# A change to a kernel

A Trainium2 kernel in raw Bass. Each change is traced through the code before it is run; then its result is given, and at the end why.

## The inputs

From the reference program:

~~~python
kernel_name = 'mk_gnn_preln_d2_gnn_r32_714f70'
~~~

The reference program's inputs, by name, type and shape:

~~~text
x: float32 [3125, 128]
src: int32 [53125]
dst: int32 [53125]
L0_gnn_W_in: float32 [128, 128]
L0_gnn_b_in: float32 [128]
L0_gnn_W1: float32 [128, 256]
L0_gnn_b1: float32 [256]
L0_gnn_W2: float32 [256, 128]
L0_gnn_b2: float32 [128]
L0_gnn_clearance: float32 [1]
L1_gnn_W1: float32 [128, 128]
L1_gnn_b1: float32 [128]
L1_gnn_W2: float32 [128, 128]
L1_gnn_b2: float32 [128]
~~~

## The kernel

This version passes the check below. Parts that the changes do not touch are left out, as marked.

~~~python
from contextlib import ExitStack
import concourse.bass as bass
from concourse import mybir
F32 = mybir.dt.float32
F16 = mybir.dt.float16
I32 = mybir.dt.int32
ALU = mybir.AluOpType
ACT = mybir.ActivationFunctionType
AX = mybir.AxisListType
NODES = 3125
P = 128
FULL = NODES // P
LAST = NODES - FULL * P
TILES = FULL + 1
SHORT = TILES - 1
STACK = 64
EDGES = 53125
FEAT = 128
HID = 256
STEPS = 12
DT = 0.5
EPS = 1e-5
GROUP_TILES = 4
GROUPS = [(0, 4), (4, 4), (8, 4), (12, 4), (16, 4), (21, 4), (20, 1)]
NG = len(GROUPS)
TAIL = NG - 1
SPANS = [(k0 * P, min(nt * P, NODES - k0 * P)) for k0, nt in GROUPS]
K_ORDER = [(k, g) for g, (k0, nt) in enumerate(GROUPS[:TAIL]) for k in range(k0, k0 + nt) if k != SHORT]
K_ORDER += [(SHORT, TAIL - 1), (GROUPS[TAIL][0], TAIL)]
HEAD = 2 * GROUP_TILES
LAST_HEAD = GROUP_TILES
WIN = 5
WINDOWS = NODES // WIN
WQ = 125
WCOLS = WINDOWS // WQ
WROW = TILES * WIN
SLOTS = 128
CHUNK = EDGES // WQ
BANK_WIN = 4
BANKS = 3
BATCH = BANKS * BANK_WIN
BATCHES = WINDOWS // BATCH
RUN = 2
EVERY = 4
TURN_AT = [2 + EVERY * g for g in range(NG)]
PROD_AT = [b + EVERY // 2 for b in TURN_AT]
LO_AT = [b + 4 for b in PROD_AT]
ENTRY_BATCHES = (LO_AT[-1] + 2) // 2 * 2
PACK = 4096
LANES = 32
BLOCK = NODES // 5
HALVES = [(0, 313), (313, BLOCK - 313)]
SUB = 5
TURNS = CHUNK // SUB
OPEN = 1
SCRATCH = TILES * FEAT + 512 + 128 + 1024 + 256 + 512
SPLIT_TOP = 14
LN_SCALE = 2.0**11
ROW_BOUND = 12.0
def gnn_kernel(nc, x, src, dst, W_in, b_in, W1, b1, W2, b2, clearance, G1, gb1, G2, gb2, out):
    ctx = ExitStack()
    with ctx:
        def sb(name, shape, dt):
            return ctx.enter_context(nc.sbuf_tensor(name, shape, dt))
        def sem(name):
            return ctx.enter_context(nc.semaphore(name))
        rdeg_dram = nc.dram_tensor("rdeg_scratch", (NODES,), F32).ap()
        dinv_dram = nc.dram_tensor("dinv_scratch", (NODES,), F32).ap()
        deg_dram = nc.dram_tensor("deg_scratch", (NODES,), F32).ap()
        packed_dram = nc.dram_tensor("packed_scratch", (EDGES,), I32).ap()
        x2_dram = nc.dram_tensor("x2_scratch", (NODES, FEAT), F32).ap()
        rest_dram = nc.dram_tensor("rest_scratch", (TILES, P, NODES), F16).ap()
# ... lines 73 to 76 left out
        lo = sb("lo", [P, TILES, FEAT], F16)
        w_in = sb("w_in", [FEAT, FEAT], F32)
        w1 = sb("w1", [FEAT, HID], F32)
        w2 = sb("w2", [FEAT, 2, FEAT], F32)
        wg = sb("wg", [FEAT, 2, FEAT], F32)
        bias = sb("bias", [P, 4, FEAT], F32)
        b1c = sb("b1c", [FEAT, 2], F32)
        ident = sb("ident", [P, P], F32)
        rest_tile = sb("rest_tile", [P, GROUP_TILES * P], F16)
        cols = sb("cols", [128, 300], F32)
        flag = sb("flag", [1, 1], I32)
        scratch = sb("scratch", [128, SCRATCH], F32)
        at = [0]
        def col(n):
            at[0] += n
            return cols[:, at[0] - n:at[0]]
        decay = col(1)
        keep = col(1)
        now_keep = col(1)
        first_scale = col(1)
        deg_sum = col(1)
        ones_col = col(1)
# ... lines 99 to 112 left out
        root = col(TILES)
        dinv = col(TILES)
        assert at[0] <= 300
        spare = cols[:, at[0] - 4 * TILES:at[0]]
        stats2 = spare[:, 0:12 * 6].rearrange("p (k s) -> p k s", s=6)
        guess = spare[:, 12 * 6:12 * 6 + TILES]
        row = scratch[:, 0:NODES]
        xload = scratch[:, 0:TILES * FEAT].rearrange("p (k f) -> p k f", f=FEAT)
        o = TILES * FEAT
        agg = [scratch[:, o:o + 512], scratch[:, o + 512:o + 640]]
        o += 640
        hid = [scratch[:, o:o + 1024].rearrange("p (h n) -> p h n", h=2),
               scratch[:, o + 1024:o + 1280].rearrange("p (h n) -> p h n", h=2)]
        squares = scratch[:, o:o + 2 * FEAT].rearrange("p (i f) -> p i f", i=2)
        ones_all = scratch[:, o + 2 * FEAT:o + 3 * FEAT]
        o += 1280
        act_out = scratch[:, o:o + 512]
        stats = scratch[:, o:o + TILES * 6].rearrange("p (k s) -> p k s", s=6)
        ones_row = scratch[0:1, o - 256:o - 128]
        assert o + 512 == SCRATCH
        half = scratch[:, :].bitcast(F16)
        nl, nr = 128 * BATCH, WROW * BATCH
        count_l = half[:, 0:128 * RUN].rearrange("p (i w) -> p i w", w=RUN)
        o = 128 * RUN
        count_r = half[:, o:o + WROW * RUN].rearrange("p (i w) -> p i w", w=RUN)
        o += WROW * RUN
        Lb, Rb = [], []
        for _ in range(2):
            Lb.append(half[:, o:o + nl].rearrange("p (b i w) -> p b i w", b=BATCH // RUN, w=RUN))
            Rb.append(half[:, o + nl:o + nl + nr].rearrange("p (b i w) -> p b i w", b=BATCH // RUN, w=RUN))
            o += nl + nr
        key_l = half[:, o:o + WINDOWS]
        key_r = half[:, o + 626:o + 626 + WINDOWS]
        o += 1252
        assert o <= SCRATCH * 2
        late = adj_flat[:, 0:(TILES - 1) * NODES].bitcast(F32).rearrange("p (r c) -> p r c", c=NODES)
        yT = [late[:, 4 * i:4 * i + 4, 1302:1302 + P] for i in range(2)]
        o = 0
        e_dst = scratch[0:WQ, o:o + CHUNK]
        e_src = scratch[0:WQ, o + CHUNK:o + 2 * CHUNK]
        o += 2 * CHUNK
        e_sk = scratch[0:WQ, o:o + CHUNK]
        e_raw = scratch[0:WQ, o + CHUNK:o + 2 * CHUNK]
        o += 2 * CHUNK
        h = 2 * o
        c625 = half[0:WQ, h:h + BLOCK]
        h += BLOCK + 1
        gL = half[0:WQ, h:h + SUB * 128].rearrange("p (c i) -> p c i", c=SUB)
        h += SUB * 128
        gR = half[0:WQ, h:h + SUB * BLOCK].rearrange("p (c i) -> p c i", c=SUB)
        h += SUB * BLOCK + 1
        g_one = half[0:WQ, h:h + 128]
        g_zero = half[0:WQ, h + 128:h + 256]
        h += 256
        g_rest = half[:, h:h + BLOCK]
        h += BLOCK + 1
        g_deg = scratch[0:1, h // 2:h // 2 + BLOCK]
        assert h // 2 + BLOCK <= SCRATCH
        room = adj_flat[0:WQ, :].bitcast(F32)
        roomi = adj_flat[0:WQ, :].bitcast(I32)
        o = [0]
        def place(n, like=room):
            o[0] += n
            return like[:, o[0] - n:o[0]]
        e_in_d = place(CHUNK + 1, roomi)
        e_in_s = place(CHUNK, roomi)
# ... lines 179 to 195 left out
        lane_i = place(WINDOWS, talli)
        row_i = place(WINDOWS, talli)
        ones16 = place(1, tall).bitcast(F16)
        o[0] += o[0] % 2
        steps16 = place((WIN + 1) * (WINDOWS + 1) // 2, tall).bitcast(F16)[:, 0:(WIN + 1) * WINDOWS].rearrange(
            "p (d q) -> p d q", d=WIN + 1)
        assert o[0] <= TILES * NODES // 2
        ps = ctx.enter_context(nc.psum_tensor("ps", [128, 8, 512], F32))
        ps_agg = [ps[:, 0, :], ps[:, 1, :], ps[:, 2, :]]
        ps_hid = [ps[:, 3, :], ps[:, 4, :]]
        ps_hid_tail = [ps[:, 7, 0:P], ps[:, 7, P:2 * P]]
        ps_out = [ps[:, 5, :], ps[:, 6, :]]
        s_x = [sem(f"x_loaded{g}") for g in range(NG)]
        s_w = sem("weights_loaded")
        s_dst = sem("destinations_loaded")
        s_src = sem("sources_loaded")
        s_decay = sem("clearance_loaded")
        s_b_in = sem("entry_weights_loaded")
        s_const = sem("search_constants_made")
        s_ident = sem("identity_made")
        s_counts = sem("one_hot_counts_made")
        s_here = sem("chunk_choices_ready")
        s_packed = sem("packed_edges_ready")
        s_packed_out = sem("packed_edges_stored")
        s_chunk = sem("chunk_rows_ready")
        s_start = sem("window_starts_ready")
        s_wedges = [sem(f"window_edges_loaded{g}") for g in range(WCOLS)]
        s_keys = sem("window_edges_based")
        s_keysT = sem("window_edges_transposed")
        s_edge = sem("slot_edges_ready")
        s_bits = sem("slot_fields_ready")
        s_steps = sem("destination_steps_ready")
        s_counted = sem("destination_steps_summed")
        s_ln = sem("norm_factors_ready")
        s_deg = sem("degrees_counted")
        s_degsum = sem("degrees_summed")
        s_flag = sem("flag_ready")
# ... lines 233 to 241 left out
        s_yTc = sem("entry_columns_copied")
        s_e = sem("entry_products_ready")
        s_v = sem("vector_chain")
        s_kc = sem("window_keys_copied")
# ... lines 246 to 299 left out
        def rows(t, dram, g):
            k0, nt = GROUPS[g]
            k1 = min(k0 + nt, FULL)
            pairs = [(t[:, k0:k1, :], dram[k0 * P:k1 * P, :].rearrange("(k p) f -> p k f", p=P))]
            if k0 + nt == TILES:
                pairs.append((t[0:LAST, SHORT, :], dram[FULL * P:NODES, :]))
            return pairs
        def parts(g):
            return 2 if sum(GROUPS[g]) == TILES else 1
        def tiles_of(t, g):
            k0, nt = GROUPS[g]
            return t[:, k0:k0 + nt, :].rearrange("p k f -> p (k f)")
        def window_layout(a):
            return a.rearrange("(g q d) -> q g d", g=WCOLS, q=WQ)
        @block.sync
        def _(sp):
# ... lines 316 to 336 left out
            with sp.If(missed != 0):
# ... lines 338 to 349 left out
                sp.wait_ge(g_degs, 16 * (5 + OPEN))
                sp.dma_start(rest_dram[SHORT, STACK:P, :], rest_dram[SHORT, 0:STACK, :]).then_inc(g_pair, 16)
                sp.dma_start(deg[0:WQ, :].rearrange("p (g d) -> p g d", g=WCOLS), window_layout(deg_dram)
                             ).then_inc(g_degl, 16)
# ... lines 354 to 360 left out
            sp.wait_ge(s_last[2], 1)
            sp.dma_start(adj[STACK:P, SHORT, :], adj[0:STACK, SHORT, :]).then_inc(s_pair, 16)
            sp.dma_start(row, rdeg_dram.rearrange("(a n) -> a n", a=1).broadcast_to((128, NODES))
                         ).then_inc(s_norms_in, 16)
            with nc.allow_non_contiguous_dma("a column of one float per node"):
# ... lines 366 to 369 left out
            for g in range(NG + 2):
# ... lines 371 to 374 left out
                if g >= 2:
# ... lines 376 to 378 left out
                    for sbuf, dram in rows(state, x2_dram, b):
                        sp.dma_start(dram, sbuf).then_inc(s_x2o[b], 16)
                    sp.dma_start(row[:, c0:c0 + n], dinv_dram[c0:c0 + n].rearrange("(a n) -> a n", a=1).broadcast_to((128, n))
                                 ).then_inc(s_dinv[b], 16)
            for g in range(NG):
                sp.wait_ge(c_lo[1], g + 1)
                for sbuf, dram in rows(state, x2_dram, g):
                    sp.dma_start(sbuf, dram).then_inc(s_x2i[g], 16)
            for g in range(NG):
                sp.wait_ge(c_use[1], g + 1)
                for sbuf, dram in rows(state, out, g):
                    sp.dma_start(dram, sbuf).then_inc(s_res, 16)
            sp.wait_ge(s_res, 16 * (NG + 1))
        @block.gpsimd
        def _(pool):
            big = dict(allow_small_or_imprecise_dtypes=True)
            nc.gpsimd.memset(e_in_d[:, CHUNK:CHUNK + 1], 1 << 20)
            nc.gpsimd.memset(state[:, SHORT, :], 0.0).then_inc(s_pad, 1)
            nc.gpsimd.iota(thresholds, pattern=[[WIN, WINDOWS]], base=0, channel_multiplier=0, **big)
            nc.gpsimd.iota(chunk_d[:, CHUNK + 1:CHUNK + 2], pattern=[[0, 1]], base=0, channel_multiplier=CHUNK, **big)
            nc.gpsimd.iota(wfirst, pattern=[[WQ * WIN, WCOLS]], base=0, channel_multiplier=WIN, **big).then_inc(s_const, 1)
            nc.gpsimd.memset(ident[:, :], 0.0).then_inc(s_ident, 1)
            pool.wait_ge(s_ident, 1)
            nc.gpsimd.memset(ones16, 1.0)
            nc.gpsimd.memset(ones_col, 1.0)
            nc.gpsimd.memset(ones_row, 1.0)
            nc.gpsimd.affine_select(out=ident[:, :], in_=ident[:, :], compare_op=ALU.not_equal, fill=1.0,
                                    base=0, pattern=[[-1, P]], channel_multiplier=1).then_inc(s_ident, 1)
            nc.gpsimd.memset(lo[:, SHORT, :], 0.0)
            nc.gpsimd.memset(dinv_col[:, SHORT:TILES], 0.0)
            nc.gpsimd.iota(count_l, pattern=[[1, 128], [0, RUN]], base=0, channel_multiplier=0, **big)
            nc.gpsimd.iota(count_r.rearrange("p (k d) w -> p k d w", d=WIN), pattern=[[1, TILES], [LANES, WIN], [0, RUN]],
                           base=1, channel_multiplier=0, **big).then_inc(s_counts, 1)
            pool.wait_ge(s_packed_out, 32)
            for g in range(WCOLS):
                pool.wait_ge(s_start, g + 1)
                nc.gpsimd.indirect_dma_start(
                    wedge_i[:, g, :], None, packed_dram.rearrange("(n o) -> n o", o=1),
                    bass.IndirectOffsetOnAxis(ap=start_i[:, g:g + 1], axis=0)).then_inc(s_wedges[g], 16)
            pool.wait_ge(s_ln, 1)
            for g, (k0, nt) in enumerate(GROUPS):
                for k in range(k0, k0 + nt):
                    last = nc.gpsimd.tensor_scalar(state[:, k, :], state[:, k, :], ln_a[:, k:k + 1], ln_b[:, k:k + 1],
                                                   ALU.mult, ALU.add)
                last.then_inc(s_y, 1)
            pool.wait_ge(s_flag, 1)
            missed = pool.value_load(flag[0:1, 0:1], min_val=0, max_val=1)
            with pool.If(missed != 0):
                pool.wait_ge(s_last[2], 1)
                nc.gpsimd.iota(c625, pattern=[[1, BLOCK]], base=0, channel_multiplier=0, **big).then_inc(g_count, 1)
                pool.wait_ge(g_pair, 16)
                def stream_rest(turn, g):
                    c0, n = SPANS[g]
                    with pool.Fori(0, TILES) as k:
                        pool.wait_ge(s_restu, (turn * NG + g) * TILES + k + OPEN)
                        pool.dma_start(rest_tile[:, 0:n],
                                       rest_dram[bass.ds(k, 1), :, c0:c0 + n].rearrange("k p d -> p (k d)")
                                       ).then_inc(s_rest[g], 16)
                with pool.Fori(0, STEPS + 2) as t:
                    for g in range(NG):
                        stream_rest(t, g)
        @block.tensor
        def _(pe):
            for done in (*s_mm, g_done, s_restu, s_hid, s_out):
                pe.sem_inc(done, OPEN)
            pe.wait_ge(s_here, 1)
            for g in range(WCOLS):
                nc.tensor.matmul(ps[0:WQ, g, 0:CHUNK + 2], here[:, g * WQ:(g + 1) * WQ], chunk_d, start=True, stop=True
                                 ).then_inc(s_chunk, 1)
            pe.wait_ge(s_ident, 2)
            for g in range(WCOLS):
                pe.wait_ge(s_keys, g + 1)
                nc.tensor.transpose(ps[:, g, 0:WQ], wedge[:, g, :], ident[0:WQ, 0:WQ]).then_inc(s_keysT, 1)
            pe.wait_ge(s_steps, 1)
            for g in range(WCOLS):
                for d in range(WIN + 1):
                    mm = nc.tensor.matmul(ps[0:WQ, 6, g * (WIN + 1) + d:g * (WIN + 1) + d + 1],
                                          steps16[:, d, g * WQ:(g + 1) * WQ], ones16[:, 0:1], start=True, stop=True)
            mm.then_inc(s_counted, 1)
            def degree_total():
                pe.wait_ge(s_deg, 1)
                nc.tensor.matmul(ps[0:1, 6, 64:65], deg_sum[0:WQ, :], ones_col[0:WQ, :], start=True, stop=True
                                 ).then_inc(s_degsum, 1)
            def entry_transpose(g):
                k0, nt = GROUPS[g]
                pe.wait_ge(s_y, g + 1)
                if g == 0:
                    pe.wait_ge(s_flag, 1)
                else:
                    pe.wait_ge(s_yTc, g)
                for i in range(nt):
                    mm = nc.tensor.transpose(ps[:, 6, i * P:(i + 1) * P], state[:, k0 + i, :], ident[:, :])
                mm.then_inc(s_yT, 1)
            def entry_product(g):
                k0, nt = GROUPS[g]
                pe.wait_ge(s_b_in, 32)
                pe.wait_ge(s_yTc, g + 1)
                if g >= 1:
                    pe.wait_ge(s_upd, g)
                nc.tensor.matmul(ps[:, 7, 0:nt * FEAT], ones_row, bias[0:1, 0:1, :].broadcast_to((1, nt, FEAT)),
                                 start=True, stop=False)
                for i in range(nt):
                    mm = nc.tensor.matmul(ps[:, 7, i * FEAT:(i + 1) * FEAT], yT[g % 2][:, i, :], w_in[:, :],
                                          start=False, stop=(i == nt - 1))
                mm.then_inc(s_e, 1)
            def window(buf, w, bank, place):
                b, i_ = w // RUN, w % RUN
                target = bank[:, 0:BANK_WIN * WROW].rearrange("p (k c) -> p k c", k=TILES)
                return nc.tensor.matmul(target[:, :, place * WIN:(place + 1) * WIN], Lb[buf][:, b, :, i_],
                                        Rb[buf][:, b, :, i_].rearrange("p (k d) -> p k d", d=WIN),
                                        start=True, stop=True)
            def multiply(u, i):
                pe.wait_ge(s_lr[u], i + 1)
                pe.wait_ge(s_ev[u], i + OPEN)
                for w in range(BATCH):
                    mm = window(u, w, ps[:, 3 * u + w // BANK_WIN, :], w % BANK_WIN)
                mm.then_inc(s_mm[u], 1)
            for b in range(ENTRY_BATCHES):
                multiply(b % 2, b // 2)
                if b == 1:
                    degree_total()
                if b in TURN_AT:
                    entry_transpose(TURN_AT.index(b))
                if b in PROD_AT:
                    entry_product(PROD_AT.index(b))
            with pe.Fori(ENTRY_BATCHES // 2, BATCHES // 2) as i:
                for u in range(2):
                    multiply(u, i)
            pe.wait_ge(s_last[0], 1)
            window(0, 0, ps[:, 6, :], 0).then_inc(s_last[1], 1)
            missed = pe.value_load(flag[0:1, 0:1], min_val=0, max_val=1)
            with pe.If(missed != 0):
                pe.wait_ge(s_last[2], 1)
                pe.wait_ge(g_conv, 1)
                def tile_sum(j, number, left):
                    first = (j * (TILES + 1) + number) * TURNS
                    pe.wait_ge(g_ready, first + 1)
                    for b, (c0, n) in enumerate(HALVES):
                        nc.tensor.matmul(ps[:, b, 0:n], g_zero, c625[:, c0:c0 + n], start=True, stop=False)
                    with pe.Fori(0, TURNS) as c:
                        pe.wait_ge(g_ready, first + c + 1)
                        for s in range(SUB):
                            for b, (c0, n) in enumerate(HALVES):
                                mm = nc.tensor.matmul(ps[:, b, 0:n], left(s), gR[:, s, c0:c0 + n],
                                                      start=False, stop=False)
                        mm.then_inc(g_done, 1)
                    for b, (c0, n) in enumerate(HALVES):
                        mm = nc.tensor.matmul(ps[:, b, 0:n], g_zero, c625[:, c0:c0 + n], start=False, stop=True)
                    mm.then_inc(g_tile, 1)
                with pe.Fori(0, 5) as j:
                    with pe.Fori(0, TILES) as k:
# ... lines 530 to 534 left out
                pe.wait_ge(g_degk, 5 + OPEN)
            def edge_sums(turn, g, split, first, part=(0, TILES)):
                c0, n = SPANS[g]
                bank = ps_agg[2 if g == TAIL else g % 2][:, 0:n]
                his, los = split
                def product(values, k, is_first, is_last):
                    return nc.tensor.matmul(bank, values[:, k, :], adj[:, k, c0:c0 + n], start=is_first, stop=is_last)
                for at in range(*part):
                    k, owner = K_ORDER[at]
                    if g == 0 and owner == 0:
                        if at == 0:
                            pe.wait_ge(his, first + 1)
                            for i in range(GROUP_TILES):
                                product(hi, K_ORDER[i][0], i == 0, False)
                            pe.wait_ge(los, first + 1)
                            for i in range(GROUP_TILES):
                                mm = product(lo, K_ORDER[i][0], False, False)
                        continue
                    if g == 0:
# ... lines 554 to 556 left out
                    if k == K_ORDER[-1][0]:
                        with pe.If(missed != 0):
                            with pe.Fori(0, TILES) as r:
                                pe.wait_ge(s_rest[g], (turn * TILES + r + 1) * 16)
                                nc.tensor.matmul(bank, hi[:, bass.ds(r, 1), :].rearrange("p k f -> p (k f)"),
                                                 rest_tile[:, 0:n], start=False, stop=False)
                                nc.tensor.matmul(bank, lo[:, bass.ds(r, 1), :].rearrange("p k f -> p (k f)"),
                                                 rest_tile[:, 0:n], start=False, stop=False).then_inc(s_restu, 1)
                    product(hi, k, at == 0, False)
                    if k != SHORT:
                        mm = product(lo, k, False, k == K_ORDER[-1][0])
                return mm
            pe.wait_ge(s_last[2], 1)
            pe.wait_ge(s_w, 16 * 8)
            def step(t, last):
                def hidden(g):
                    n = SPANS[g][1]
                    pe.wait_ge(s_aggT, t * NG + g + 1 + OPEN)
                    pe.wait_ge(s_gelu, t * 2 * NG + (2 * g if g < TAIL else 0) + OPEN)
                    for h in range(2):
                        nc.tensor.matmul(ps_hid_tail[h] if g == TAIL else ps_hid[h][:, 0:n], w1[:, h * FEAT:(h + 1) * FEAT],
                                         agg[g == TAIL][:, 0:n], start=True, stop=True).then_inc(s_hid, 1)
                def outputs(g):
                    nt = GROUPS[g][1]
                    pe.wait_ge(s_gelu, t * 2 * NG + 2 * g + 2 + OPEN)
                    pe.wait_ge(s_tanh, t * NG + (g if g < TAIL else 0) + OPEN)
                    for i in range(nt):
                        for h in range(2):
                            mm = nc.tensor.matmul(ps_out[g == TAIL][:, i * FEAT:(i + 1) * FEAT],
                                                  hid[g == TAIL][:, h, i * P:(i + 1) * P], w2[:, h, :],
                                                  start=(h == 0), stop=(h == 1))
                    mm.then_inc(s_out, 1)
                for g in range(NG):
                    if g == 0:
# ... lines 591 to 608 left out
            with pe.Fori(0, STEPS - 1) as t:
                step(t, False)
            step(STEPS - 1, True)
            for layer in range(2):
                def product(g):
                    nt = GROUPS[g][1]
                    pe.wait_ge(c_aggT[layer], g + 1)
                    if 0 < g < TAIL:
                        pe.wait_ge(c_use[layer], g)
                    for i in range(nt):
                        mm = nc.tensor.matmul(ps_out[g == TAIL][:, i * FEAT:(i + 1) * FEAT],
                                              agg[g == TAIL][:, i * P:(i + 1) * P], wg[:, layer, :],
                                              start=True, stop=True)
                    mm.then_inc(c_out[layer], 1)
                for g in range(NG):
                    if 2 <= g < TAIL:
# ... lines 625 to 628 left out
                              (LAST_HEAD if layer == 0 and g == 0 else 0, TILES)).then_inc(c_agg[layer], 1)
                    if g >= 1:
                        product(g - 1)
                    if layer == 0 and g == 3:
                        pe.wait_ge(s_sq, 1)
                        nc.tensor.matmul(ps[:, 7, 0:1], ones_all, top[:, 0:1], start=True, stop=True).then_inc(s_sqT, 1)
                product(TAIL)
        @block.scalar
        def _(act):
            def split_hi(group, state_count, factor):
                act.wait_ge(s_upd, state_count)
                nc.scalar.activation(tiles_of(hi, group), tiles_of(state, group), ACT.Copy, scale=factor
                                     ).then_inc(s_hi, 1)
            for done in (*s_ev, s_gelu, s_tanh):
                act.sem_inc(done, OPEN)
            with nc.allow_non_contiguous_dma("one float on every partition"):
                act.dma_start(decay, clearance.rearrange("(a f) -> a f", a=1).broadcast_to((128, 1))).then_inc(s_decay, 16)
            act.dma_start(w_in[:, :], W_in).then_inc(s_b_in, 16)
            act.dma_start(bias[0:1, 0, :], b_in.rearrange("(a f) -> a f", a=1)).then_inc(s_b_in, 16)
            act.wait_ge(s_packed_out, 32)
            act.dma_start(w1[:, :], W1).then_inc(s_w, 16)
            act.dma_start(w2[:, :, :], W2.rearrange("(h p) f -> p h f", p=FEAT)).then_inc(s_w, 16)
            act.dma_start(wg[:, 0, :], G1).then_inc(s_w, 16)
            act.dma_start(wg[:, 1, :], G2).then_inc(s_w, 16)
            for i, b in enumerate((b2, gb1, gb2)):
                act.dma_start(bias[:, i + 1, :], b.rearrange("(a f) -> a f", a=1).broadcast_to((P, FEAT))
                              ).then_inc(s_w, 16)
            with nc.allow_non_contiguous_dma("a bias of 256 as two columns"):
                act.dma_start(b1c[:, :], b1.rearrange("(h p) -> p h", p=FEAT)).then_inc(s_w, 16)
            def slot_edges(g):
                act.wait_ge(s_keysT, g + 1)
                nc.scalar.activation(edge_i[:, g * WQ:(g + 1) * WQ], ps[:, g, 0:WQ], ACT.Relu).then_inc(s_edge, 1)
            def slot_keys(g):
                act.wait_ge(s_bits, g + 1)
                q = slice(g * WQ, (g + 1) * WQ)
                nc.scalar.activation(key_l[:, q], row_i[:, q], ACT.Copy)
                nc.scalar.activation(key_r[:, q], lane_i[:, q], ACT.Copy).then_inc(s_kc, 1)
# ... lines 666 to 672 left out
            def entry_copy(g):
                nt = GROUPS[g][1]
                act.wait_ge(s_yT, g + 1)
                if g >= 2:
                    act.wait_ge(s_e, g - 1)
                nc.scalar.activation(yT[g % 2][:, 0:nt, :], ps[:, 6, 0:nt * P].rearrange("p (k f) -> p k f", f=P),
                                     ACT.Relu).then_inc(s_yTc, 1)
            def entry_tanh(g):
                act.wait_ge(s_e, g + 1)
                nc.scalar.activation(tiles_of(state, g), ps[:, 7, 0:GROUPS[g][1] * FEAT], ACT.Tanh).then_inc(s_upd, 1)
            def evict(u, i):
                act.wait_ge(s_mm[u], i + 1 + OPEN)
                nc.scalar.activation(
                    adj[:, :, bass.ds((i * 2 + u) * BATCH * WIN, BATCH * WIN)].rearrange(
                        "p k (b c) -> p b k c", b=BANKS),
                    ps[:, 3 * u:3 * u + 3, 0:BANK_WIN * WROW].rearrange(
                        "p b (k c) -> p b k c", k=TILES), ACT.Copy).then_inc(s_ev[u], 1)
            for b in range(ENTRY_BATCHES):
                evict(b % 2, b // 2)
                if b in TURN_AT:
                    entry_copy(TURN_AT.index(b))
                if b in PROD_AT:
                    entry_tanh(PROD_AT.index(b))
                    split_hi(PROD_AT.index(b), PROD_AT.index(b) + 1, first_scale)
            with act.Fori(ENTRY_BATCHES // 2, BATCHES // 2) as i:
                for u in range(2):
                    evict(u, i)
            act.wait_ge(s_last[1], 1)
            nc.scalar.activation(
                adj[:, :, NODES - WIN:NODES],
                ps[:, 6, 0:BANK_WIN * WROW].rearrange("p (k c) -> p k c", k=TILES)[:, :, 0:WIN],
                ACT.Copy).then_inc(s_last[2], 1)
            act.wait_ge(s_deg1, 1)
            nc.scalar.activation(root[0:WQ, :], root[0:WQ, :], ACT.Sqrt).then_inc(s_sqrt, 1)
            def step(t, last):
                def gelu(g):
                    n = SPANS[g][1]
                    act.wait_ge(s_out, t * NG + (g if g < TAIL else 0) + OPEN)
                    for h in range(2):
                        act.wait_ge(s_hid, t * 2 * NG + 2 * g + (2 if g == TAIL else h + 1) + OPEN)
                        nc.scalar.activation(hid[g == TAIL][:, h, 0:n],
                                             ps_hid_tail[h] if g == TAIL else ps_hid[h][:, 0:n], ACT.Gelu,
                                             bias=b1c[:, h:h + 1], scale=now_unscale
                                             ).then_inc(s_gelu, 1)
                def tanh(g):
                    n = GROUPS[g][1] * FEAT
                    act.wait_ge(s_bias, t * NG + g + 1)
                    act.wait_ge(s_upd, (t + 1) * NG + g)
                    nc.scalar.activation(act_out[:, 0:n], ps_out[g == TAIL][:, 0:n], ACT.Tanh
                                         ).then_inc(s_tanh, 1)
                def next_hi(g):
                    split_hi(g, (t + 1) * NG + g + 1, next_scale[:, :])
                def norm_hi(g):
                    act.wait_ge(s_t, g + 1)
                    nc.scalar.activation(tiles_of(hi, g), tiles_of(state, g), ACT.Relu).then_inc(c_hi[0], 1)
# ... lines 728 to 756 left out
            with act.Fori(0, STEPS - 1) as t:
                step(t, False)
            step(STEPS - 1, True)
            act.wait_ge(s_top, 1)
# ... lines 761 to 766 left out
        def _(dve):
            chain = [0]
            def link(ins):
                chain[0] += 1
                ins.then_inc(s_v, 1)
                dve.wait_ge(s_v, chain[0])
            V = nc.vector
# ... lines 774 to 784 left out
            link(V.tensor_scalar(past, thresholds, chunk_d[:, CHUNK:CHUNK + 1], None, ALU.is_gt))
            V.scalar_tensor_tensor(out=here, in0=thresholds, scalar=first, in1=past, op0=ALU.is_gt, op1=ALU.subtract
                                   ).then_inc(s_here, 1)
            for g in range(WCOLS):
# ... lines 789 to 801 left out
            link(V.memset(pow2, 1.0 / (2 * DT)))
            link(V.tensor_tensor_scan(bound[:, 1:STEPS + 1], decay.broadcast_to((128, STEPS)), pow2[:, 1:STEPS + 1], 2.0,
                                      ALU.mult, ALU.add))
            def power_of_two(dst_, inverse, src_):
                link(V.tensor_scalar(dst_.bitcast(I32), src_.bitcast(I32), 0x7F800000, None, ALU.bitwise_and))
                link(V.tensor_scalar(inverse.bitcast(I32), dst_.bitcast(I32), -1.0, float(254 << 23),
                                     ALU.mult, ALU.add))
            power_of_two(pow2, scale, bound)
            link(V.tensor_scalar(scale, scale, 2.0**SPLIT_TOP, None, ALU.mult))
            V.tensor_scalar(first_scale, scale[:, 0:1], 1 / DT, None, ALU.mult)
            V.tensor_scalar(unscale, pow2, 2.0**-SPLIT_TOP * DT, None, ALU.mult).then_inc(s_tab, 1)
            mv = mean_var[:, :].rearrange("p (k s) -> p k s", s=2)
            def row_statistics(g):
                k0, nt = GROUPS[g]
                for k in range(k0, k0 + nt):
                    last_ = V.bn_stats(stats[:, k, :], state[:, k, :])
                return last_
            def variances():
                for k in range(TILES):
                    last_ = V.bn_aggr(mv[:, k, :], stats[:, k, :])
                link(last_)
                return V.tensor_scalar(ln_b[:, :], mv[:, :, 1], EPS, None, ALU.add)
            def key_group(g):
                dve.wait_ge(s_wedges[g], 16)
                V.tensor_scalar(wedge[:, g, :], wedge_i[:, g, :], wbase[:, g:g + 1], float(LANES * 1023), ALU.subtract,
                                ALU.min).then_inc(s_keys, 1)
            def key_fields(g):
                dve.wait_ge(s_edge, g + 1)
                q = slice(g * WQ, (g + 1) * WQ)
                V.tensor_scalar(row_i[:, q], edge_i[:, q], P - 1, None, ALU.bitwise_and)
                V.tensor_scalar(lane_i[:, q], edge_i[:, q], 7, None, ALU.arith_shift_right).then_inc(s_bits, 1)
# ... lines 833 to 841 left out
            def degree_steps():
                dve.wait_ge(s_kc, WCOLS)
                for d in range(WIN + 1):
                    last_ = V.tensor_scalar(steps16[:, d, :], key_r, float(LANES * d + 1), None, ALU.is_ge)
                last_.then_inc(s_steps, 1)
            def degrees():
                dve.wait_ge(s_counted, 1)
                sums = ps[0:WQ, 6, 0:WCOLS * (WIN + 1)].rearrange("p (g d) -> p g d", d=WIN + 1)
                link(V.tensor_copy(root[0:WQ, :].rearrange("p (g d) -> p g d", d=WIN), sums[:, :, 1:WIN + 1]))
                link(V.tensor_tensor(deg[0:WQ, :].rearrange("p (g d) -> p g d", d=WIN), sums[:, :, 0:WIN],
                                     root[0:WQ, :].rearrange("p (g d) -> p g d", d=WIN), ALU.subtract))
                V.tensor_reduce(deg_sum[0:WQ, :], deg[0:WQ, :], AX.X, ALU.add).then_inc(s_deg, 1)
            def norm_factors():
                dve.wait_ge(s_std, 1)
                link(V.reciprocal(ln_a[:, :], ln_a[:, :]))
                V.scalar_tensor_tensor(out=ln_b[:, :], in0=mv[:, :, 0], scalar=-1.0, in1=ln_a[:, :], op0=ALU.mult,
                                       op1=ALU.mult).then_inc(s_ln, 1)
            def lo_of(group, values, factor):
                k0, nt = GROUPS[group]
                k1 = min(k0 + nt, FULL)
                op = ALU.max if factor is None else ALU.mult
                if k1 < k0 + nt:
                    V.scalar_tensor_tensor(out=hi[STACK:P, SHORT, :], in0=values[0:STACK, SHORT, :],
                                           scalar=0.0 if factor is None else factor[0:STACK, :],
                                           in1=hi[0:STACK, SHORT, :], op0=op, op1=ALU.subtract)
                return V.scalar_tensor_tensor(out=lo[:, k0:k1, :], in0=values[:, k0:k1, :],
                                              scalar=0.0 if factor is None else factor,
                                              in1=hi[:, k0:k1, :], op0=op, op1=ALU.subtract)
            def split_lo(group, hi_count, factor):
                dve.wait_ge(s_hi, hi_count)
                lo_of(group, state, factor).then_inc(s_lo, 1)
            def bias_of(row_, nt):
                return bias[:, row_:row_ + 1, :].broadcast_to((P, nt, FEAT))
            def one_hots(u, first_window, nw):
                b, w = max(nw // RUN, 1), min(nw, RUN)
                for buf, keys, counts in ((Lb[u], key_l, count_l), (Rb[u], key_r, count_r)):
                    m = buf.shape[2]
                    k_ = keys[:, bass.ds(first_window, nw)].rearrange("p (b o w) -> p b o w", o=1, w=w)
                    c_ = counts[:, :, 0:w].rearrange("p (o i) w -> p o i w", o=1)
                    last_ = V.tensor_tensor(buf[:, 0:b, :, 0:w], c_.broadcast_to((128, b, m, w)),
                                            k_.broadcast_to((128, b, m, w)), ALU.is_equal)
                return last_
            def batch(u, i):
                dve.wait_ge(s_mm[u], i + OPEN)
                one_hots(u, (i * 2 + u) * BATCH, BATCH).then_inc(s_lr[u], 1)
            dve.wait_ge(s_counts, 1)
            for b in range(ENTRY_BATCHES):
# ... lines 889 to 899 left out
                if b in LO_AT:
                    split_lo(LO_AT.index(b), LO_AT.index(b) + 1, first_scale)
            with dve.Fori(ENTRY_BATCHES // 2, BATCHES // 2) as i:
                for u in range(2):
# ... lines 904 to 907 left out
            with dve.If(missed != 0):
# ... lines 909 to 916 left out
                def turns(j, number, with_left):
                    first_turn = (j * (TILES + 1) + number) * TURNS
                    with dve.Fori(0, TURNS) as c:
                        dve.wait_ge(g_conv, j * per_block + number + 2)
                        dve.wait_ge(g_done, first_turn + c + OPEN)
                        for s in range(SUB):
                            at_ = bass.ds(c * SUB + s, 1)
                            if with_left:
                                V.tensor_scalar(gL[:, s, :], c625[:, 0:128], e_sk[:, at_], None, ALU.is_equal)
                            last_ = V.tensor_scalar(gR[:, s, :], c625, e_dst[:, at_], None, ALU.is_equal)
                        last_.then_inc(g_ready, 1)
                    dve.wait_ge(g_tile, j * (TILES + 1) + number + 1)
                per_block = TILES + 2
                with dve.Fori(0, 5) as j:
                    V.tensor_copy(e_sk, e_src).then_inc(g_conv, 1)
                    with dve.Fori(0, TILES) as k:
# ... lines 933 to 938 left out
                        for b, (c0, n_) in enumerate(HALVES):
                            last = V.tensor_tensor(
                                adj[:, bass.ds(k, 1), bass.ds(j * BLOCK + c0, n_)].rearrange("p k d -> p (k d)"),
                                ps[:, b, 0:n_], g_rest[:, c0:c0 + n_], ALU.subtract)
                        last.then_inc(g_kept, 1)
                        V.tensor_scalar(e_sk, e_sk, -float(P), None, ALU.add).then_inc(g_conv, 1)
                    turns(j, TILES, False)
                    dve.wait_ge(g_degs, (j + OPEN) * 16)
                    for b, (c0, n_) in enumerate(HALVES):
# ... lines 948 to 960 left out
            def step(t, last):
                def means(g):
                    c0, n_ = SPANS[g]
                    dve.wait_ge(s_agg, t * NG + g + 1)
                    dve.wait_ge(s_hid, t * 2 * NG + (2 * g if g < TAIL else 0) + OPEN)
                    V.tensor_tensor(agg[g == TAIL][:, 0:n_], ps_agg[2 if g == TAIL else g % 2][:, 0:n_],
                                    row[:, c0:c0 + n_], ALU.mult).then_inc(s_aggT, 1)
                def add_bias(g):
                    nt = GROUPS[g][1]
                    dve.wait_ge(s_out, t * NG + g + 1 + OPEN)
                    p_ = ps_out[g == TAIL][:, 0:nt * FEAT].rearrange("p (k f) -> p k f", f=FEAT)
                    V.tensor_tensor(p_, p_, bias_of(1, nt), ALU.add).then_inc(s_bias, 1)
                def update(g):
                    n_ = GROUPS[g][1] * FEAT
                    dve.wait_ge(s_tanh, t * NG + g + 1 + OPEN)
                    V.scalar_tensor_tensor(out=tiles_of(state, g), in0=tiles_of(state, g), scalar=now_keep,
                                           in1=act_out[:, 0:n_], op0=ALU.mult, op1=ALU.add).then_inc(s_upd, 1)
                def next_lo(g):
                    split_lo(g, (t + 1) * NG + g + 1, next_scale[:, :])
# ... lines 980 to 983 left out
                if last:
                    last_step(means, add_bias, update)
                    return
                for g in range(TAIL):
                    if g >= 2:
# ... lines 989 to 1008 left out
            def add_loops(g):
                k0, nt = GROUPS[g]
                k1 = min(k0 + nt, FULL)
                diag = adj_flat[:, k0 * span:k1 * span].rearrange("p (k r) -> p k r", r=span)[:, :, 0:P]
                last_ = V.tensor_tensor(diag, diag, ident[:, :].rearrange("p (o d) -> p o d", o=1).broadcast_to((P, k1 - k0, P)),
                                        ALU.add)
                if k1 < k0 + nt:
                    for p0 in (0, STACK):
                        corner = adj_flat[p0:p0 + LAST, FULL * span:FULL * span + LAST]
                        last_ = V.tensor_tensor(corner, corner, ident[p0:p0 + LAST, p0:p0 + LAST], ALU.add)
                last_.then_inc(s_diag, 1)
# ... lines 1020 to 1037 left out
            def row_factors(k0, k1):
                k_ = slice(k0, k1)
                a_, b_, t_ = ln_a[:, k_], ln_b[:, k_], guess[:, k_]
                link(V.tensor_scalar(b_, mv[:, k_, 1], EPS, None, ALU.add))
                link(V.tensor_scalar(t_.bitcast(I32), b_.bitcast(I32), 1, None, ALU.arith_shift_right))
# ... lines 1043 to 1051 left out
            def norm_rows(g):
                k0, nt = GROUPS[g]
                dve.wait_ge(s_fac, 1 if g < 3 else 2 if g < 5 else 3)
                dve.wait_ge(s_x2o[g], 16 * parts(g))
                for k in range(k0, k0 + nt):
                    last_ = V.tensor_scalar(state[:, k, :], state[:, k, :], ln_a[:, k:k + 1], ln_b[:, k:k + 1],
                                            ALU.mult, ALU.add)
                last_.then_inc(s_t, 1)
            def norm_lo(g):
                dve.wait_ge(s_t, g + 1)
                dve.wait_ge(c_hi[0], g + 1)
                lo_of(g, state, None).then_inc(c_lo[0], 1)
# ... lines 1064 to 1104 left out
                def scaled(g):
                    c0, n_ = SPANS[g]
                    dve.wait_ge(c_agg[layer], g + 1)
                    if layer == 0:
                        dve.wait_ge(s_dinv[g], 16)
                    if 0 < g < TAIL:
                        dve.wait_ge(c_out[layer], g)
                    V.tensor_tensor(agg[g == TAIL][:, 0:n_], ps_agg[2 if g == TAIL else g % 2][:, 0:n_],
                                    row[:, c0:c0 + n_], ALU.mult).then_inc(c_aggT[layer], 1)
# ... lines 1114 to 1135 left out
                def next_layer_lo(g):
                    dve.wait_ge(c_hi[1], g + 1)
                    lo_of(g, state, top[:, 2:3]).then_inc(c_lo[1], 1)
# ... lines 1139 to 1171 left out
_INS = ["x", "src", "dst", "L0_gnn_W_in", "L0_gnn_b_in", "L0_gnn_W1", "L0_gnn_b1", "L0_gnn_W2", "L0_gnn_b2",
        "L0_gnn_clearance", "L1_gnn_W1", "L1_gnn_b1", "L1_gnn_W2", "L1_gnn_b2"]
_OUTS = [((NODES, FEAT), "float32")]
def kernel(**inputs):
# ... lines 1176 to 1181 left out
    for name in _INS:
        a = _np.ascontiguousarray(inputs[name])
        arrays[f"in_{name}_dram"] = a
        args.append(nc.dram_tensor(f"in_{name}_dram", a.shape, _mybir.dt.from_np(a.dtype), kind="ExternalInput").ap())
    for i, (shape, dtype) in enumerate(_OUTS):
        dt = _mybir.dt.from_np(_np.dtype(dtype))
        args.append(nc.dram_tensor(f"out_{i}_dram", shape, dt, kind="ExternalOutput").ap())
# ... lines 1189 to 1193 left out
~~~

## The check

Each version is built for the chip and then run in the instruction-level simulator with its race detector on. The run must end, and the outputs must be finite and agree with the reference within bounds. A version can fail by a data race, a semaphore race, a deadlock, NaN or inf, wrong values, a read of memory that it has not written, or a refusal by the build. The simulator fills memory that was never written with NaN and refuses most reads of bytes that still belong to an earlier tile.

## Change 1, to the kernel above

~~~diff
--- before.py
+++ after.py
@@ -4,6 +4,7 @@
 F32 = mybir.dt.float32
 F16 = mybir.dt.float16
 I32 = mybir.dt.int32
+BF16 = mybir.dt.bfloat16
 ALU = mybir.AluOpType
 ACT = mybir.ActivationFunctionType
 AX = mybir.AxisListType
@@ -128,7 +129,6 @@
         o += 1280
         act_out = scratch[:, o:o + 512]
         stats = scratch[:, o:o + TILES * 6].rearrange("p (k s) -> p k s", s=6)
-        ones_row = scratch[0:1, o - 256:o - 128]
         assert o + 512 == SCRATCH
         half = scratch[:, :].bitcast(F16)
         nl, nr = 128 * BATCH, WROW * BATCH
@@ -146,6 +146,10 @@
         o += 1252
         assert o <= SCRATCH * 2
         late = adj_flat[:, 0:(TILES - 1) * NODES].bitcast(F32).rearrange("p (r c) -> p r c", c=NODES)
+        terms = STACK + 1
+        halves = [late[0:terms, 8, c:c + FEAT // 2].bitcast(BF16) for c in range(1302, 1302 + 2 * FEAT, FEAT // 2)]
+        bias_ones, bias_terms, term_hi, term_mid = halves
+        term_rest = [late[0:terms, 9, c:c + FEAT] for c in range(1302, 1302 + 2 * FEAT, FEAT)]
         yT = [late[:, 4 * i:4 * i + 4, 1302:1302 + P] for i in range(2)]
         o = 0
         e_dst = scratch[0:WQ, o:o + CHUNK]
@@ -211,6 +215,9 @@
         s_src = sem("sources_loaded")
         s_decay = sem("clearance_loaded")
         s_b_in = sem("entry_weights_loaded")
+        s_b_room = sem("entry_bias_cleared")
+        s_terms = sem("entry_bias_terms_ready")
+        s_tc = sem("entry_bias_chain")
         s_const = sem("search_constants_made")
         s_ident = sem("identity_made")
         s_counts = sem("one_hot_counts_made")
@@ -401,14 +408,30 @@
             pool.wait_ge(s_ident, 1)
             nc.gpsimd.memset(ones16, 1.0)
             nc.gpsimd.memset(ones_col, 1.0)
-            nc.gpsimd.memset(ones_row, 1.0)
             nc.gpsimd.affine_select(out=ident[:, :], in_=ident[:, :], compare_op=ALU.not_equal, fill=1.0,
                                     base=0, pattern=[[-1, P]], channel_multiplier=1).then_inc(s_ident, 1)
             nc.gpsimd.memset(lo[:, SHORT, :], 0.0)
+            nc.gpsimd.memset(bias_ones, 1.0)
+            nc.gpsimd.memset(bias[0:terms, 0, :], 0.0).then_inc(s_b_room, 1)
             nc.gpsimd.memset(dinv_col[:, SHORT:TILES], 0.0)
             nc.gpsimd.iota(count_l, pattern=[[1, 128], [0, RUN]], base=0, channel_multiplier=0, **big)
             nc.gpsimd.iota(count_r.rearrange("p (k d) w -> p k d w", d=WIN), pattern=[[1, TILES], [LANES, WIN], [0, RUN]],
                            base=1, channel_multiplier=0, **big).then_inc(s_counts, 1)
+            pool.wait_ge(s_b_in, 64)
+            b_ = bias[0:terms, 0, :]
+            nc.gpsimd.tensor_copy(term_hi, b_).then_inc(s_tc, 1)
+            pool.wait_ge(s_tc, 1)
+            nc.gpsimd.tensor_tensor(term_rest[0], b_, term_hi, ALU.subtract).then_inc(s_tc, 1)
+            pool.wait_ge(s_tc, 2)
+            nc.gpsimd.tensor_copy(term_mid, term_rest[0]).then_inc(s_tc, 1)
+            pool.wait_ge(s_tc, 3)
+            nc.gpsimd.tensor_tensor(term_rest[1], term_rest[0], term_mid, ALU.subtract).then_inc(s_tc, 1)
+            pool.wait_ge(s_tc, 4)
+            nc.gpsimd.tensor_copy(bias_terms[0:32, :], term_hi[0:32, :]).then_inc(s_tc, 1)
+            pool.wait_ge(s_tc, 5)
+            nc.gpsimd.tensor_copy(bias_terms[32:64, :], term_mid[32:64, :]).then_inc(s_tc, 1)
+            pool.wait_ge(s_tc, 6)
+            nc.gpsimd.tensor_copy(bias_terms[64:terms, :], term_rest[1][64:terms, :]).then_inc(s_terms, 1)
             pool.wait_ge(s_packed_out, 32)
             for g in range(WCOLS):
                 pool.wait_ge(s_start, g + 1)
@@ -469,18 +492,25 @@
                 for i in range(nt):
                     mm = nc.tensor.transpose(ps[:, 6, i * P:(i + 1) * P], state[:, k0 + i, :], ident[:, :])
                 mm.then_inc(s_yT, 1)
-            def entry_product(g):
+            def entry_product(g, part):
                 k0, nt = GROUPS[g]
-                pe.wait_ge(s_b_in, 32)
+                if part == 1:
+                    for i in range(nt // 2, nt):
+                        mm = nc.tensor.matmul(ps[:, 7, i * FEAT:(i + 1) * FEAT], yT[g % 2][:, i, :], w_in[:, :],
+                                              start=False, stop=(i == nt - 1))
+                    mm.then_inc(s_e, 1)
+                    return
+                pe.wait_ge(s_b_in, 64)
+                pe.wait_ge(s_terms, 1)
                 pe.wait_ge(s_yTc, g + 1)
                 if g >= 1:
                     pe.wait_ge(s_upd, g)
-                nc.tensor.matmul(ps[:, 7, 0:nt * FEAT], ones_row, bias[0:1, 0:1, :].broadcast_to((1, nt, FEAT)),
+                nc.tensor.matmul(ps[:, 7, 0:nt * FEAT], bias_ones,
+                                 bias_terms.rearrange("p (o f) -> p o f", o=1).broadcast_to((terms, nt, FEAT)),
                                  start=True, stop=False)
-                for i in range(nt):
-                    mm = nc.tensor.matmul(ps[:, 7, i * FEAT:(i + 1) * FEAT], yT[g % 2][:, i, :], w_in[:, :],
-                                          start=False, stop=(i == nt - 1))
-                mm.then_inc(s_e, 1)
+                for i in range(nt // 2):
+                    nc.tensor.matmul(ps[:, 7, i * FEAT:(i + 1) * FEAT], yT[g % 2][:, i, :], w_in[:, :],
+                                     start=False, stop=False)
             def window(buf, w, bank, place):
                 b, i_ = w // RUN, w % RUN
                 target = bank[:, 0:BANK_WIN * WROW].rearrange("p (k c) -> p k c", k=TILES)
@@ -500,7 +530,9 @@
                 if b in TURN_AT:
                     entry_transpose(TURN_AT.index(b))
                 if b in PROD_AT:
-                    entry_product(PROD_AT.index(b))
+                    entry_product(PROD_AT.index(b), 0)
+                if b - 1 in PROD_AT:
+                    entry_product(PROD_AT.index(b - 1), 1)
             with pe.Fori(ENTRY_BATCHES // 2, BATCHES // 2) as i:
                 for u in range(2):
                     multiply(u, i)
@@ -644,7 +676,9 @@
             with nc.allow_non_contiguous_dma("one float on every partition"):
                 act.dma_start(decay, clearance.rearrange("(a f) -> a f", a=1).broadcast_to((128, 1))).then_inc(s_decay, 16)
             act.dma_start(w_in[:, :], W_in).then_inc(s_b_in, 16)
-            act.dma_start(bias[0:1, 0, :], b_in.rearrange("(a f) -> a f", a=1)).then_inc(s_b_in, 16)
+            act.wait_ge(s_b_room, 1)
+            for p in (0, 32, 64):
+                act.dma_start(bias[p:p + 1, 0, :], b_in.rearrange("(a f) -> a f", a=1)).then_inc(s_b_in, 16)
             act.wait_ge(s_packed_out, 32)
             act.dma_start(w1[:, :], W1).then_inc(s_w, 16)
             act.dma_start(w2[:, :, :], W2.rearrange("(h p) f -> p h f", p=FEAT)).then_inc(s_w, 16)
@@ -691,9 +725,9 @@
                 evict(b % 2, b // 2)
                 if b in TURN_AT:
                     entry_copy(TURN_AT.index(b))
-                if b in PROD_AT:
-                    entry_tanh(PROD_AT.index(b))
-                    split_hi(PROD_AT.index(b), PROD_AT.index(b) + 1, first_scale)
+                if b - 1 in PROD_AT:
+                    entry_tanh(PROD_AT.index(b - 1))
+                    split_hi(PROD_AT.index(b - 1), PROD_AT.index(b - 1) + 1, first_scale)
             with act.Fori(ENTRY_BATCHES // 2, BATCHES // 2) as i:
                 for u in range(2):
                     evict(u, i)
~~~

### Trace

1. The hunks in order.
- `BF16` is added.
- `ones_row` leaves `scratch`.
- New views of `adj_flat` through `late`: `bias_ones`, `bias_terms`, `term_hi`, `term_mid` (bf16, row 8) and `term_rest` (fp32, row 9), partitions 0 to 64.
- New semaphores `s_b_room`, `s_terms`, `s_tc`.
- Pool: `memset(bias_ones, 1.0)`, `memset(bias[0:terms, 0, :], 0.0)`, a seven-instruction split chain behind `s_b_in` 64.
- PE: `entry_product` in two parts on bank 7; part 1 runs one batch later and increments `s_e`.
- ACT: three bias DMAs to partitions 0, 32, 64 behind `s_b_room`.
- ACT: `entry_tanh` and `split_hi` move one batch later.

2. Shapes. `terms` = 65. `range(1302, 1558, 64)` gives 1302, 1366, 1430, 1494: four views of 64 fp32, or 128 bf16 each. `term_rest` starts at 1302 and 1430. The bias matmul has lhsT [65, 128] and rhs [65, nt, 128], both bf16 from partition 0, so the output is [128, nt·128], at most 512 columns. The Pool copies start at partitions 0, 32 and 64 and touch SBUF only. The subtractions mix fp32 and bf16 inputs; the Trainium skill does not say whether that is refused.

3. Where do the new views lie? `adj_flat` bitcasts to fp32 as 24·3125 fp16 = 37500 fp32, so `late` has 12 rows of 3125 fp32. Row 8, column 1302 is fp32 index 8·3125 + 1302 = 26302. In fp16 that is 52604 = 16·3125 + 2604, so `adj` tile 16, columns 2604 to 3115. Row 9 starts at 29427, tile 18, columns 2604 to 3115, ending at 29683. `yT` uses rows 0 to 7, so there is no overlap with it.

4. Does `evict` overwrite these columns while they are live? Batch b writes columns 60b to 60b+59. Column 2604 falls in batch 43. `TURN_AT` = 2, 6, …, 26; `PROD_AT` = 4, 8, …, 28; `LO_AT` = 8, …, 32; `ENTRY_BATCHES` = 34. The last read of `bias_ones` is the bias matmul at b = 28. `evict` of batch 43 waits `act.wait_ge(s_mm[u], i + 1 + OPEN)`, raised by a later matmul. The Trainium skill, "PSUM — Partial Sum Buffer", states that matmuls complete in program order, so this wait covers the read. The Pool chain precedes that matmul through `pe.wait_ge(s_terms, 1)`.

5. Do the views overlap the early buffers? `room` and `roomi` also view `adj_flat`, and `place` fills them from index 0, with the bound `o[0] <= TILES * NODES // 2` = 39062. The printed placements are `e_in_d` 426, `e_in_s` 425, `lane_i` 625, `row_i` 625, `ones16` 1 and `steps16` 6·626/2 = 1878. That totals about 4000 fp32. The placements on lines 179 to 195 are left out, so the full total cannot be formed. The printed ones end far below 26302, and the passing `yT` already lives from index 1302 only after these are used. The new memset of `bias_ones` runs at the very start, so only the distance of 26302 protects it.

6. Who writes each new name before its first read? `bias_ones`: the Pool memset, with no increment of its own. `bias[0:65, 0, :]`: the memset raising `s_b_room`, then three DMAs. `term_hi`, `term_rest[0]`, `term_mid`, `term_rest[1]`: each written over all 65 partitions and read after `pool.wait_ge(s_tc, n)`, n = 1 to 4. `bias_terms`: partitions 0–31, 32–63 and 64 are written by three copies, covering all 65. The PE read of `bias_ones` follows `s_terms`, raised by a later Pool instruction. The Trainium skill, "GPSIMD Engine Reference", states that an instruction completes only when all eight cores are done, and each core takes its shares in order. So `s_terms` = 1 implies every core finished the earlier memset.

7. Semaphore counts. `s_b_in` gets 16 from `w_in` and 3·16 from the bias rows: 64. Both printed waits ask for 64, the full total, so partial fills cannot meet them. Any other waiter on `s_b_in` would be in left-out lines; only `entry_product` is printed as a user. `s_tc` climbs 1 to 6, each increment followed by its own wait before the next. The bias DMAs follow `act.wait_ge(s_b_room, 1)`, which orders them after the zeroing.

8. A cycle at start? ACT waits for `s_b_room`; Pool reaches it after waiting only on its own `s_ident`. Pool then waits for `s_b_in` 64, whose DMAs ACT issues before `act.wait_ge(s_packed_out, 32)`. `s_const` and `s_counts` are raised before the new Pool wait. `s_terms` depends on neither PE nor DVE, so the PE wait at b = 4 can be met.

9. Values. Partition 0 of `bias_terms` holds hi = bf16(b), partition 32 holds mid = bf16(b − hi), partition 64 holds bf16(b − hi − mid). All other partitions come from zeros and hold 0. With a ones lhsT the product is hi + mid + rest, about 24 bits of b, accumulated in fp32. The other bias slots 1 to 3 are separate columns.

10. The split accumulation group. For g = 0, nt = 4: at b = 4 the bias matmul with `start=True` and i = 0, 1; then `multiply(1, 2)` at b = 5 writes banks 3 to 5; then i = 2, 3 with `start=False`. The `start=True` matmuls in between touch other banks, so the written-bits of bank 7 stay set and the later products add. Bank 6 transposes come at b = 6, not between the parts. For g = 6, nt = 1: part 0 at b = 28 loops `range(0)`, part 1 at b = 29 runs i = 0 with `stop=True`, so `mm` is bound. Group (21, 4) behaves like g = 0. Part 1 reads `yT[g % 2]` after the `s_yTc` wait of part 0 on the same queue.

11. Bank 7 and `yT` reuse. `entry_tanh(g)` waits `s_e` ≥ g+1, raised only by the last matmul of part 1. Part 0 of g+1 waits `s_upd` ≥ g+1, raised by that tanh. `entry_copy(g)` waits `s_e` ≥ g−1 before overwriting `yT[g % 2]`, covering both parts of g−2.

12. A cycle from the later batch? PE at b = 5 needs `s_ev[1]` ≥ 3, from `evict` at ACT b = 3. ACT at b = 5 does `evict`, then waits `s_e` 1, which PE raises right after `multiply` at b = 5. PE part 0 at b = 8 needs `s_upd` 1 from ACT b = 5 and `s_yTc` 2 from ACT b = 6. DVE `split_lo(0)` at b = 8 waits `s_hi` 1 from ACT b = 5, which needs only batches up to 5. Last trip: b = 29 < 34 on PE and ACT, `split_lo(6)` at b = 32. The DVE entry lines 889 to 899 are left out.

13. Weighing. No printed wait is unsatisfiable, and no printed access lacks an order. The riskiest new access is the early memset of `bias_ones` in `adj_flat` row 8 and its PE read, closed by `pe.wait_ge(s_terms, 1)` and, against `evict`, by the `s_mm` wait. The residual risks are an overlap with the unprinted early placements and a refusal of the mixed-dtype Pool subtraction. The forecast is a pass.

Verdict before the run: it passes the check (chance of passing: 72 in 100).

### Result

The version failed with a data race.

~~~text
RaceCondition: Serialization hazard (Pool instruction with Q7 core 0 reading SBUF partitions 64-79 then Pool instruction with Q7 core 4 reading SBUF partitions 64-79): the earlier instruction is Pool instruction #27 and engine Pool is only synchronized with Pool instructions through #26 when the current instruction issues; two Q7 cores both reading, or both writing, the same 16 SBUF partitions at the same time can corrupt data and hang the Pool engine (seen on trn2 hardware). Make the Pool engine wait for the earlier instruction's completion before it issues the current one.
Earlier instruction:
I-241 :  PL TensorCopy wait:S[entry_bias_chain]>=6 out=[dt.bfloat16@adj_set+5052796:[[78126, 1], [1, 128]]] in=[dt.float32@adj_set+2529587:[[39063, 1], [1, 128]]]  update:S[entry_bias_terms_ready]++1
Current instruction:
I-246 :  PL DMACopy out=[dt.int32@adj_set+5729:[[39063, 125], [1, 128]]] in=[dt.int32@packed_scratch_set:[[1, 53125], [1, 1]], dt.int32@adj_set+3589:[[39063, 125], [1, 1]], R[Pool_last_index_244]] queue=qPoolDynamic mode=Copy oob_is_err=True cce_op=AluOpType.bypass single_packet=False ant_dge_precooked=False  update:S[window_edges_loaded0]+=16
~~~

## Trying a fix

The earlier instruction, I-241 (#27), is the last copy of the split chain, `nc.gpsimd.tensor_copy(bias_terms[64:terms, :], ...)`, added by the change. Its operands start at partition 64, and cores are counted from there, so core 0 reads partitions 64-79. The current one, I-246, is the first `indirect_dma_start` (g = 0): its `start_i` offsets start at partition 0, so core 4 reads 64-79. Pool waits for `s_tc` 6, covering #26, but never for the copy's own `s_terms`; `s_packed_out` and `s_start` do not cover it. A repair must wait for that completion before the first gather. One wait behind the copy covers all five gathers. The copies at partitions 0 and 32 are already followed by `s_tc` waits 5 and 6.

~~~diff
--- before.py
+++ after.py
@@ -433,4 +433,5 @@
             pool.wait_ge(s_tc, 6)
             nc.gpsimd.tensor_copy(bias_terms[64:terms, :], term_rest[1][64:terms, :]).then_inc(s_terms, 1)
+            pool.wait_ge(s_terms, 1)
             pool.wait_ge(s_packed_out, 32)
             for g in range(WCOLS):
~~~

The wait extends Pool's synchronization from #26 to #27 before any gather issues. The copy raises `s_terms` to 1 by itself, and PE only waits on that count, so no cycle or count conflict arises. What stays open is what the stop hid: the bf16 bias matmul, the split accumulation group on bank 7 and the bf16 and fp32 views in `adj_flat`, which the printed waits appear to order. A pass is likely. Chance of passing: 88 in 100.

The patched version passed the check.

The run confirms that the missing Pool wait was the reported race and that the changes the stop had hidden pass with it, though the patched version was not run on a chip. The patch cures the fault. It gives up only the overlap of the last copy with the first gather and keeps the whole change.

## Why change 1 failed

The deciding rule comes from the message: two Q7 cores both reading, or both writing, the same 16 partitions need a Pool wait between them, even on different bytes. The Trainium skill, "GPSIMD Engine Reference", warns that consecutive Pool instructions are no barrier between cores. Before the change, the gathers followed `memset`, `affine_select` and `iota` over views that start at partition 0, so each core kept to its own partitions.

The trace in hindsight. No step looked at the Pool instruction after the last copy. Step 7 checked "`s_tc` climbs 1 to 6, each increment followed by its own wait"; the seventh instruction raises `s_terms`, and the failing version has no Pool wait on it. That gap is printed. Step 13's "no printed access lacks an order" is therefore false.

Step 6 cited the GPSIMD page for completion on all eight cores and passed over that page's warning that Pool order is no barrier between cores. Its conclusion about the memset needs no fixed core per partition and stands; what it did not ask is whether the next Pool instruction may overlap the last copy.

Step 7's "only `entry_product` is printed as a user" is a slip: Pool's `pool.wait_ge(s_b_in, 64)` is printed too, and the same step counts it in "Both printed waits". Step 5's "The printed ones end far below 26302" is not shown by the printed lines. The left-out placements come before `lane_i`, `row_i`, `ones16` and `steps16`, so the ends of those four are not known, and the printed bound of 39062 lies above 26302. Steps 10, 11 and 12, on bank 7 and the later batch, hold, and the patched version passed with those parts unchanged.

To carry over. Count the Q7 cores of each Pool compute instruction from the start partition of its operand. Where two Pool instructions make different cores read, or different cores write, the same 16 partitions, or where one reads what a different core wrote, check that Pool waits for the earlier one's completion before it issues the later one. An indirect DMA's offset read counts as such a read. A wait by another engine on the completion semaphore does not by itself hold Pool back.
